# Coarser expert-weight hi/lo splitting, and sharing the hidden activation's high half between the Scalar and Vector engines in the expert loop

A Trainium2 kernel in raw Bass, reviewed for correctness before it was run.

## The reference

~~~python
import numpy as np
import jax
import jax.numpy as jnp
def _softmax(x, axis=-1):
    return jax.nn.softmax(x, axis=axis)
def _gelu(x):
    return jax.nn.gelu(x, approximate=True)
def _silu(x):
    return jax.nn.silu(x)
def _sigmoid(x):
    return jax.nn.sigmoid(x)
def _layernorm(x, axis=-1, eps=1e-05):
    m = jnp.mean(x, axis=axis, keepdims=True)
    v = jnp.var(x, axis=axis, keepdims=True)
    return (x - m) / jnp.sqrt(v + eps)
def _scatter_add(tgt, idx, src, axis=0):
    return tgt.at[idx].add(src)
def _segment_sum(src, seg, n):
    return jax.ops.segment_sum(src, seg, n)
kernel_name = 'mk_conv_attn_hybrid_d2_conv_nchw512_r2_9337fd'
def setup_inputs(seed: int=0):
    np.random.seed(seed)
    _w = jnp.asarray
    def _rec_inputs():
        import jax
        import jax.numpy as jnp
        _gk = jax.random.key(seed)
        x = 7.22e-05 + 1 * jax.random.normal(jax.random.fold_in(_gk, 1), (4, 256, 32, 32), jnp.float32)
        return x
    x = _rec_inputs()
    def _L0_conv_setup():
        import jax, jax.numpy as jnp
        import numpy as np
        NUM_GROUPS = 32
        EPS = 1e-05
        def _group_norm(x, weight, bias):
            b, c, h, w = x.shape
            xg = x.reshape(b, NUM_GROUPS, c // NUM_GROUPS, h, w)
            mean = jnp.mean(xg, axis=(2, 3, 4), keepdims=True)
            var = jnp.var(xg, axis=(2, 3, 4), keepdims=True)
            xg = (xg - mean) * jax.lax.rsqrt(var + EPS)
            xn = xg.reshape(b, c, h, w)
            return xn * weight[None, :, None, None] + bias[None, :, None, None]
        key = jax.random.key(seed)
        ks = jax.random.split(key, 4)
        C = 256
        x = jax.random.normal(ks[0], (4, C, 32, 32), dtype=jnp.float32)
        gn_weight = jnp.ones((C,), jnp.float32)
        gn_bias = jnp.zeros((C,), jnp.float32)
        qkv_w = jax.random.normal(ks[1], (3 * C, C), dtype=jnp.float32) / np.sqrt(C)
        qkv_b = jnp.zeros((3 * C,), jnp.float32)
        out_w = jax.random.normal(ks[2], (C, C), dtype=jnp.float32) / np.sqrt(C)
        out_b = jnp.zeros((C,), jnp.float32)
        return {'x': x, 'gn_weight': gn_weight, 'gn_bias': gn_bias, 'qkv_w': qkv_w, 'qkv_b': qkv_b, 'out_w': out_w, 'out_b': out_b}
    _L0_conv_all = _L0_conv_setup()
    _L0_conv_in = {k: v for k, v in _L0_conv_all.items() if k in ('gn_weight', 'gn_bias', 'qkv_w', 'qkv_b', 'out_w', 'out_b')}
    del _L0_conv_all
    def _L1_attn_setup():
        import jax, jax.numpy as jnp
        import numpy as np
        D = 256
        def _resmlp(x, W1, W2):
            return x + jax.nn.silu(x @ W1) @ W2
        key = jax.random.key(seed)
        ks = jax.random.split(key, 12)
        s = 1.0 / np.sqrt(D)
        mk = lambda k: jax.random.normal(k, (D, D), dtype=jnp.float32) * s
        return {'x': jax.random.normal(ks[0], (4, 2048, D), dtype=jnp.float32), 'qW1': mk(ks[1]), 'qW2': mk(ks[2]), 'kW1': mk(ks[3]), 'kW2': mk(ks[4]), 'vW1': mk(ks[5]), 'vW2': mk(ks[6]), 'aWq': mk(ks[7]), 'aWk': mk(ks[8]), 'aWv': mk(ks[9]), 'Wout': mk(ks[10])}
    _L1_attn_all = _L1_attn_setup()
    _L1_attn_in = {k: v for k, v in _L1_attn_all.items() if k in ('qW1', 'qW2', 'kW1', 'kW2', 'vW1', 'vW2', 'aWq', 'aWk', 'aWv', 'Wout')}
    del _L1_attn_all
    def _L1_ffn_setup():
        import jax, jax.numpy as jnp
        import numpy as np
        NUM_EXPERTS = 8
        TOP_K = 2
        LN_EPS = 1e-05
        def _layernorm(x, g, b):
            mu = jnp.mean(x, axis=-1, keepdims=True)
            var = jnp.mean(jnp.square(x - mu), axis=-1, keepdims=True)
            return (x - mu) * jax.lax.rsqrt(var + LN_EPS) * g + b
        key = jax.random.key(seed)
        ks = jax.random.split(key, 8)
        B, S, D, F, E = (8, 2048, 256, 1024, NUM_EXPERTS)
        return {'x': jax.random.normal(ks[0], (B, S, D), dtype=jnp.float32), 'gate_w': jax.random.normal(ks[1], (D, E), dtype=jnp.float32) * 0.02, 'w1': jax.random.normal(ks[2], (E, D, F), dtype=jnp.float32) * 0.02, 'b1': jnp.zeros((E, F), dtype=jnp.float32), 'w2': jax.random.normal(ks[3], (E, F, D), dtype=jnp.float32) * 0.02, 'b2': jnp.zeros((E, D), dtype=jnp.float32), 'ln_g': jnp.ones((D,), dtype=jnp.float32), 'ln_b': jnp.zeros((D,), dtype=jnp.float32)}
    _L1_ffn_all = _L1_ffn_setup()
    _L1_ffn_in = {k: v for k, v in _L1_ffn_all.items() if k in ('gate_w', 'w1', 'b1', 'w2', 'b2', 'ln_g', 'ln_b')}
    del _L1_ffn_all
    return {'x': x, 'L0_conv_gn_weight': _L0_conv_in['gn_weight'], 'L0_conv_gn_bias': _L0_conv_in['gn_bias'], 'L0_conv_qkv_w': _L0_conv_in['qkv_w'], 'L0_conv_qkv_b': _L0_conv_in['qkv_b'], 'L0_conv_out_w': _L0_conv_in['out_w'], 'L0_conv_out_b': _L0_conv_in['out_b'], 'L1_attn_qW1': _L1_attn_in['qW1'], 'L1_attn_qW2': _L1_attn_in['qW2'], 'L1_attn_kW1': _L1_attn_in['kW1'], 'L1_attn_kW2': _L1_attn_in['kW2'], 'L1_attn_vW1': _L1_attn_in['vW1'], 'L1_attn_vW2': _L1_attn_in['vW2'], 'L1_attn_aWq': _L1_attn_in['aWq'], 'L1_attn_aWk': _L1_attn_in['aWk'], 'L1_attn_aWv': _L1_attn_in['aWv'], 'L1_attn_Wout': _L1_attn_in['Wout'], 'L1_ffn_gate_w': _L1_ffn_in['gate_w'], 'L1_ffn_w1': _L1_ffn_in['w1'], 'L1_ffn_b1': _L1_ffn_in['b1'], 'L1_ffn_w2': _L1_ffn_in['w2'], 'L1_ffn_b2': _L1_ffn_in['b2'], 'L1_ffn_ln_g': _L1_ffn_in['ln_g'], 'L1_ffn_ln_b': _L1_ffn_in['ln_b']}
def reference(x, L0_conv_gn_weight, L0_conv_gn_bias, L0_conv_qkv_w, L0_conv_qkv_b, L0_conv_out_w, L0_conv_out_b, L1_attn_qW1, L1_attn_qW2, L1_attn_kW1, L1_attn_kW2, L1_attn_vW1, L1_attn_vW2, L1_attn_aWq, L1_attn_aWk, L1_attn_aWv, L1_attn_Wout, L1_ffn_gate_w, L1_ffn_w1, L1_ffn_b1, L1_ffn_w2, L1_ffn_b2, L1_ffn_ln_g, L1_ffn_ln_b):
    import jax
    import jax.numpy as jnp
    def _L0_conv_ref(x, gn_weight, gn_bias, qkv_w, qkv_b, out_w, out_b):
        import jax, jax.numpy as jnp
        import numpy as np
        NUM_GROUPS = 32
        EPS = 1e-05
        def _group_norm(x, weight, bias):
            b, c, h, w = x.shape
            xg = x.reshape(b, NUM_GROUPS, c // NUM_GROUPS, h, w)
            mean = jnp.mean(xg, axis=(2, 3, 4), keepdims=True)
            var = jnp.var(xg, axis=(2, 3, 4), keepdims=True)
            xg = (xg - mean) * jax.lax.rsqrt(var + EPS)
            xn = xg.reshape(b, c, h, w)
            return xn * weight[None, :, None, None] + bias[None, :, None, None]
        b, c, h, w = x.shape
        xn = _group_norm(x, gn_weight, gn_bias)
        qkv = jnp.einsum('bchw,oc->bohw', xn, qkv_w) + qkv_b[None, :, None, None]
        q, k, v = jnp.split(qkv, 3, axis=1)
        q = q.transpose(0, 2, 3, 1).reshape(b, h * w, c)
        k = k.reshape(b, c, h * w)
        v = v.transpose(0, 2, 3, 1).reshape(b, h * w, c)
        scores = jnp.einsum('bic,bcj->bij', q, k) * c ** (-0.5)
        attn = jax.nn.softmax(scores, axis=-1)
        out = jnp.einsum('bij,bjc->bic', attn, v)
        out = out.reshape(b, h, w, c).transpose(0, 3, 1, 2)
        out = jnp.einsum('bchw,oc->bohw', out, out_w) + out_b[None, :, None, None]
        return out + xn
    def _L1_attn_ref(x, qW1, qW2, kW1, kW2, vW1, vW2, aWq, aWk, aWv, Wout):
        import jax, jax.numpy as jnp
        import numpy as np
        D = 256
        def _resmlp(x, W1, W2):
            return x + jax.nn.silu(x @ W1) @ W2
        q = _resmlp(x, qW1, qW2) @ aWq
        k = _resmlp(x, kW1, kW2) @ aWk
        v = _resmlp(x, vW1, vW2) @ aWv
        attn = jnp.einsum('bqd,bkd->bqk', q, k)
        attn = jax.nn.softmax(attn, axis=1)
        out = jnp.einsum('bqk,bkd->bqd', attn, v)
        return out @ Wout
    def _L1_ffn_ref(x, gate_w, w1, b1, w2, b2, ln_g, ln_b):
        import jax, jax.numpy as jnp
        import numpy as np
        NUM_EXPERTS = 8
        TOP_K = 2
        LN_EPS = 1e-05
        def _layernorm(x, g, b):
            mu = jnp.mean(x, axis=-1, keepdims=True)
            var = jnp.mean(jnp.square(x - mu), axis=-1, keepdims=True)
            return (x - mu) * jax.lax.rsqrt(var + LN_EPS) * g + b
        B, S, D = x.shape
        E = gate_w.shape[1]
        x_norm = _layernorm(x, ln_g, ln_b)
        xf = x_norm.reshape(B * S, D)
        logits = xf @ gate_w
        probs = jax.nn.softmax(logits, axis=-1)
        dispatch_w, expert_idx = jax.lax.top_k(probs, TOP_K)
        combine = jnp.sum(jax.nn.one_hot(expert_idx, E, dtype=xf.dtype) * dispatch_w[..., None], axis=1)
        out = jnp.zeros_like(xf)
        for e in range(E):
            h = jax.nn.gelu(xf @ w1[e] + b1[e], approximate=False)
            y = h @ w2[e] + b2[e]
            out = out + combine[:, e:e + 1] * y
        return x + out.reshape(B, S, D)
    def _gn(v, G=32, eps=1e-05):
        B_, C_, H_, W_ = v.shape
        g = v.reshape(B_, G, C_ // G, H_, W_)
        m = jnp.mean(g, axis=(2, 3, 4), keepdims=True)
        s = jnp.var(g, axis=(2, 3, 4), keepdims=True)
        return ((g - m) / jnp.sqrt(s + eps)).reshape(v.shape)
    def _ln_c(v, eps=1e-06):
        m = jnp.mean(v, axis=1, keepdims=True)
        s = jnp.var(v, axis=1, keepdims=True)
        return (v - m) / jnp.sqrt(s + eps)
    def _ln_t(v, eps=1e-05):
        m = jnp.mean(v, axis=-1, keepdims=True)
        s = jnp.var(v, axis=-1, keepdims=True)
        return (v - m) / jnp.sqrt(s + eps)
    def _to_tokens(v):
        B_, C_, H_, W_ = v.shape
        return v.reshape(B_, C_, H_ * W_).transpose(0, 2, 1)
    def _from_tokens(t, like):
        B_, C_, H_, W_ = like.shape
        return t.transpose(0, 2, 1).reshape(B_, C_, H_, W_)
    x = _L0_conv_ref(x, L0_conv_gn_weight, L0_conv_gn_bias, L0_conv_qkv_w, L0_conv_qkv_b, L0_conv_out_w, L0_conv_out_b)
    t = _to_tokens(x)
    t = t + _L1_attn_ref(_ln_t(t), L1_attn_qW1, L1_attn_qW2, L1_attn_kW1, L1_attn_kW2, L1_attn_vW1, L1_attn_vW2, L1_attn_aWq, L1_attn_aWk, L1_attn_aWv, L1_attn_Wout)
    t = t + _L1_ffn_ref(_ln_t(t), L1_ffn_gate_w, L1_ffn_w1, L1_ffn_b1, L1_ffn_w2, L1_ffn_b2, L1_ffn_ln_g, L1_ffn_ln_b)
    x = _from_tokens(t, x)
    return x
_drawn_inputs = setup_inputs
def setup_inputs(seed=0):
    import zlib
    import numpy as np
    out = dict(_drawn_inputs(seed))
    spreads = {'L0_conv_gn_weight': (1.0, 0.2),
     'L0_conv_gn_bias': (0.0, 0.1),
     'L0_conv_qkv_b': (0.0, 0.1),
     'L0_conv_out_b': (0.0, 0.1),
     'L1_ffn_b1': (0.0, 0.8),
     'L1_ffn_b2': (0.0, 0.787),
     'L1_ffn_ln_g': (1.0, 0.6),
     'L1_ffn_ln_b': (0.0, 0.8)}
    factors = {'L1_ffn_gate_w': 4.202, 'L1_ffn_w1': 5.065, 'L1_ffn_w2': 4.727}
    for name, (base, spread) in spreads.items():
        noise = np.random.default_rng([zlib.crc32(name.encode()), seed]).standard_normal(out[name].shape)
        drawn = base * np.exp(spread * noise) if base else spread * noise
        out[name] = jnp.asarray(drawn.astype(out[name].dtype))
    for name, factor in factors.items():
        out[name] = (out[name] * factor).astype(out[name].dtype)
    return out
~~~

## The kernel before

This version passed the check below.

Parts that the change does not touch are left out, as marked.

~~~python
from contextlib import ExitStack
import concourse.bass as bass
from concourse import mybir
P = 128
ALU = mybir.AluOpType
ACT = mybir.ActivationFunctionType
AXX = mybir.AxisListType.X
F32 = mybir.dt.float32
F32R = mybir.dt.float32r
I32 = mybir.dt.int32
PASSES = ((0, 0), (0, 1), (1, 0))
Q1, K1, V1, AQ, AK, SQ, VO, VA, QA, KA, VB = range(11)
DIRECT = 5
def at(turn, per_turn, n):
    return turn * per_turn + n
def hybrid_block_kernel(nc, x, q_w, k_w, v_w, oT, q_b, v_b, out_b, gn, W1, W2T, a_qk, a_vT, Wout,
                        gate_w, w1, b1, w2, b2, ln_g, ln_b, out):
    B, C, T = x.shape
    KC = C // P
    NT = T // P
    HALF = 512
    NH = T // HALF
    TOK = B * T
    TILES = TOK // P
    E = gate_w.shape[1]
    FF = w1.shape[2]
    FC = FF // P
    GROUP = C // 32
    STEP = 256
    SUB = STEP // P
    STEPS = TOK * 2 // STEP + E
    PAIRS = STEPS // 2
    GN_EPS = LN_EPS = 1e-5
    SKIP = 2 * TOK
    CAP = TOK + STEP
    ROW = C + 16
    WEIGHT, NUMBER = C, C + E
    PAD = E * CAP
    A_STEPS = 12
    B_STEPS = STEPS - A_STEPS
    LOOP_AT = A_STEPS // 2
# ... lines 42 to 45 left out
    acc_d = nc.dram_tensor("acc_rows", (TOK, C), F32, kind="Internal").ap()
    sorted_d = nc.dram_tensor("sorted_rows", (PAD + STEP, ROW), F32, kind="Internal").ap()
# ... lines 48 to 51 left out
    with ctx:
        def psum(name, cols):
            return ctx.enter_context(nc.psum_tensor(name, [P, cols], F32))
        def sem(name):
            return ctx.enter_context(nc.semaphore(name))
        def sb(name, shape, dt=F32, scope=ctx):
            return scope.enter_context(nc.sbuf_tensor(name, shape, dt))
# ... lines 59 to 205 left out
        G, G_OLD = TILES // 4, (TILES - NT) // 4
# ... lines 207 to 217 left out
        S = {}
# ... lines 219 to 289 left out
        rows_free = signal("rows_free")
        tab_a = signal("tab_a")
        tab_b = signal("tab_b")
        pad_made = signal("pad_made")
        pad_in = signal("pad_in")
        w1_in = [signal(f"w1_in{n}") for n in range(2)]
        w2_in = [signal(f"w2_in{n}") for n in range(2)]
        b_in = [signal(f"b_in{n}") for n in range(2)]
        ws_act = signal("ws_act")
        ws_dve = signal("ws_dve")
        g_in = [signal(f"g_in{n}") for n in range(2)]
        noted = signal("noted")
        xt_mm = signal("xt_mm")
        xt_hi = signal("xt_hi")
        xt_lo = signal("xt_lo")
        h_mm = signal("h_mm")
        h_act = signal("h_act")
        h_hi = signal("h_hi")
        h_lo = signal("h_lo")
        y_mm = signal("y_mm")
        y_dve = signal("y_dve")
        y_act = signal("y_act")
# ... lines 312 to 318 left out
        def parts(kind, operand, half):
            return [(kind, operand, half, m) for m in range(KC)]
        R = (parts("u", 0, 0) + parts("u", 1, 0) + parts("p", 0, 0) + parts("p", 1, 0)
             + parts("u", 0, 1) + parts("u", 1, 1) + parts("u", 2, 0) + parts("p", 0, 1)
             + parts("u", 2, 1) + parts("p", 1, 1))
        R += [("v", 2, j, 0) for j in range(NT // 2)]
        RG = len(R)
        R_DVE = [sum(k != "v" for k, *_ in R[:g + 1]) for g in range(RG)]
        RD = R_DVE[-1]
        R_BANKS = (4, 5, 6, 7)
        TN_AT = 5
        H1_AT = 8
        GATE_AT = 10
        GATE_MM = {13 + n: range(2 * n, 2 * n + 2) for n in range(NT // 2)}
        GATE_READ = 17
        PE_GN = {14: 0, 18: 1}
        DVE_GN = {10: 0, 15: 1, 18: 2, 19: 3}
        GN_BANK = 1
        RANK_AT = 21
        RANK_BANK = 3
        CNT = NT * E
        EARLY = {4: (0, 1), 5: (2, 3), 6: (4, 5), 7: (6, 7)}
        W_AT = {0: (0,), 1: (1,), 3: (2,), 4: (3,), 5: (4,), 6: (5,), 7: (6, 7)}
        RESIDUAL_AT = {1: (0, 1), 2: (2, 3), 5: (4, 5), 6: (6, 7)}
        STATS_AT = {(0, 1): 0, (0, 3): 1}
        NORMAL_AT = {(0, 6): 0, (1, 1): 1}
        AFFINE_AT = {(1, 1): (0, 0), (1, 2): (0, 1), (1, 5): (1, 0), (1, 6): (1, 1)}
        TURN_AT = {(1, 5): 0, (2, 0): 1, (2, 3): 2, (2, 6): 3}
        COLUMNS_AT = {(2, 0): 0, (2, 3): 1, (2, 6): 2, (3, 1): 3}
        GATE_TILES_AT = {(3, 2): (0, 1), (3, 3): (2, 3), (3, 4): (4, 5), (3, 5): (6, 7)}
        READ_AT = (3, 7)
        TOPS_AT = {(4, 0): (0, 1, 2), (4, 1): (3, 4, 5), (4, 2): (6, 7)}
        CHOOSE_AT = (4, 3)
        RANKS_AT = (4, 5)
        EXP_AT = (4, 7)
        SLOTS_AT = (5, 0)
        WEIGH_AT = (5, 1)
        TABLE_AT = {(5, 2): 0, (5, 4): 1, (5, 6): 2, (9, 2): 3}
        ROWS_AT = {5: (0,), 6: (1, 2, 3), 7: (4, 5), 8: (6, 7)}
        STREAM_AT = {(4, 0): 0, (4, 2): 1, (5, 1): 2, (5, 5): 3, (6, 1): 4, (6, 5): 5, (7, 1): 6, (7, 5): 7}
        PADS_AT = {6: (0, 1), 7: (2, 3, 4), 9: (5, 6, 7, 8)}
        ROWS_OUT_AT = 8
        OUT_FIRST = 3
        FOLDS = (SQ, VO, VA, QA, KA, VB)
        FOLD_BANK = (4, 5, 4, 5, 6, 7)
        FOLD_AT = (1, 2, 5, 6, 7, 8)
        HI_AT = (3, 4, 6, 7, 8, 9)
        block = ctx.enter_context(nc.Block())
        PJ = 8
        def is_live(eng, i):
            return eng.If(eng.value_load(live[0:1, bass.ds(i, 1)], min_val=0, max_val=1) == 1)
        def final_step(eng):
            return eng.value_load(last_step[0:1, 0:1], min_val=STEPS - E - 1, max_val=STEPS - 1)
        def lanes(a):
            return a[:, :].rearrange("p (i n) -> p i n", n=2)
        A_IN = 8 * 16
        B_IN = 14 * 16
        @block.sync
        def _(sp):
# ... lines 378 to 398 left out
            def image(b, first, last):
                if not last:
                    sp.wait_ge(av_mm, at(b, NT, NT))
                    sp.sem_inc(sp_held, 1)
                    sp.dma_start(xn[:, :, :], x_d[b + 1] if isinstance(b, int) else
                                 x_d[bass.ds(b + 1, 1)].rearrange("b p k t -> (b p) k t")
                                 ).then_inc(x_in, 16)
            def rows_of(b):
                sp.wait_ge(r_ready, at(b, NT, NT))
                sp.sem_inc(sp_held, 1)
                sp.dma_start(acc_t[:, bass.ds(b * NT, NT), :], r_out[:, :, :]).then_inc(tok_out, 16)
            image(0, True, False)
# ... lines 411 to 414 left out
            sp.wait_ge(r_mm, B * RG)
            sp.wait_ge(tab_a, 1)
            def weights(n, e):
                sp.dma_start(w1r[:, n, :].rearrange("p (k f) -> p k f", k=KC),
                             w1_d[bass.ds(e, 1)].rearrange("e p k f -> (e p) k f")).then_inc(w1_in[n], 16)
                sp.dma_start(w2r[:, n, :].rearrange("p (f c) -> p f c", f=FC),
                             w2_d[bass.ds(e, 1)].rearrange("e p f c -> (e p) f c")).then_inc(w2_in[n], 16)
            def no_weights(n, u):
                sp.wait_ge(w1_in[n], at(u, 16, 0))
                sp.sem_inc(w1_in[n], 16)
                sp.wait_ge(w2_in[n], at(u, 16, 0))
                sp.sem_inc(w2_in[n], 16)
            def biases(n, e):
                sp.dma_start(b1t[:, n, :], b1[bass.ds(e, 1)].rearrange("e p f -> (e p) f")
                             ).then_inc(b_in[n], 16)
                sp.dma_start(b2t[:, n, :], b2[bass.ds(e, 1), :].to_broadcast((P, C))).then_inc(b_in[n], 16)
            def gather(s, n, first):
                if not first:
                    sp.wait_ge(xt_mm, at(s, 1, -1))
                    sp.sem_inc(sp_held, 1)
                    sp.wait_ge(noted, at(s, 2, -2))
                    sp.sem_inc(sp_held, 1)
                row = sp.value_load(row_of[0:1, bass.ds(s, 1)], min_val=0, max_val=PAD)
                sp.dma_start(xg[:, n, :, :], sorted_d[bass.ds(row, STEP), :].rearrange("(h p) c -> p h c", p=P)
                             ).then_inc(g_in[n], 16)
            def expert(s):
                return sp.value_load(expert_of[0:1, bass.ds(s, 1)], min_val=0, max_val=E - 1)
            def load_weights(s, n, u):
                sp.wait_ge(ws_act, at(s, 8, -8))
                sp.sem_inc(sp_held, 1)
                sp.wait_ge(ws_dve, at(s, 8, -8))
                sp.sem_inc(sp_held, 1)
                with sp.If(sp.value_load(fresh[0:1, bass.ds(s, 1)], min_val=0, max_val=1) == 1):
                    weights(n, expert(s))
                with sp.Else():
                    no_weights(n, u)
            def load_biases(s, n):
                sp.wait_ge(h_act, at(s, FC, -FC))
                sp.sem_inc(sp_held, 1)
                sp.wait_ge(y_dve, at(s, 1, -1))
                sp.sem_inc(sp_held, 1)
                biases(n, expert(s))
            weights(0, expert(0))
            biases(0, expert(0))
            sp.wait_ge(rows_free, B)
            gather(0, 0, True)
# ... lines 461 to 463 left out
            def steps(i):
                for n in range(2):
                    s = i * 2 + n
                    unrolled = isinstance(i, int)
                    if unrolled and s == A_STEPS - 2:
                        sp.wait_ge(tab_b, 1)
                    load_weights(s + 2, n, i + 1)
                    if unrolled and s == A_STEPS - 2:
                        sp.wait_ge(pad_in, (E + 1) * 16)
                        sp.wait_ge(rows_in, B * NT * 2 * 16)
                    gather(s + 2, n, False)
                    if not (unrolled and s == 0):
                        load_biases(s + 1, 1 - n)
                    if unrolled:
                        if s in PADS_AT:
                            write_pads(PADS_AT[s])
                        if s == ROWS_OUT_AT:
                            rows_of(B - 1)
            def write_pads(experts):
                sp.wait_ge(tab_b, 1)
                sp.wait_ge(pad_made, 2)
                for e in experts:
                    at_row = sp.value_load(pad_at[0:1, e:e + 1], min_val=0, max_val=PAD - STEP) if e < E else PAD
                    sp.dma_start(sorted_d[bass.ds(at_row, STEP), :].rearrange("(h p) c -> p h c", p=P),
                                 pad_row[:, :].unsqueeze(1).to_broadcast((P, SUB, ROW))).then_inc(pad_in, 16)
            for i in range(LOOP_AT):
                steps(i)
            with sp.Fori(LOOP_AT, PAIRS) as i:
                with is_live(sp, i):
                    steps(i)
            sp.wait_ge(tab_b, 2)
            sp.wait_ge(tok_out, (B + 1) * 16)
            def rows_read(groups):
# ... lines 497 to 506 left out
            sp.wait_ge(added, at(old, SUB * 16, 0))
            sp.sem_inc(sp_held, 1)
            rows_read(range(G_OLD))
            tokens_out(range(OUT_FIRST))
            s_end = final_step(sp)
            sp.wait_ge(added, at(s_end, SUB * 16, SUB * 16))
            sp.sem_inc(sp_held, 1)
            rows_read(range(G_OLD, G))
            tokens_out(range(OUT_FIRST, G))
            for n in range(2):
                sp.wait_ge(g_in[n], at(s_end, 8, 24))
                sp.sem_inc(sp_held, 1)
            sp.wait_ge(b_in[0], at(s_end, 16, 48))
            sp.sem_inc(sp_held, 1)
            sp.wait_ge(o_out, G * 16)
        @block.gpsimd
        def _(pool):
# ... lines 524 to 635 left out
            def steps(i):
                for n in range(2):
# ... lines 638 to 640 left out
                    if isinstance(i, int):
                        if s + 1 in ROWS_AT:
                            send_rows(B - 1, ROWS_AT[s + 1])
            pool.wait_ge(tab_a, 1)
            note_step(0, 0, 0)
            note_step(1, 1, 0)
# ... lines 647 to 652 left out
            for i in range(LOOP_AT):
                if i == LOOP_AT - 1:
                    pool.wait_ge(tab_b, 1)
                steps(i)
            pool.wait_ge(tok_out, (B + 1) * 16)
# ... lines 658 to 661 left out
        def _(act):
# ... lines 663 to 667 left out
            def folded_hi(n):
                act.wait_ge(w_fold, FOLD_AT[n])
                if FOLDS[n] == VA:
                    a.copy(raw_vo[:, :], bank(FOLD_BANK[n])).then_inc(vo_ready, 1)
                a.copy(flat_h[:, FOLDS[n], :], bank(FOLD_BANK[n])).then_inc(w_hi, 1)
            def norm_hi(b, k):
                act.wait_ge(xn_done, at(b, KC, k + 1))
                a.copy(xs[0][:, k, :], xn[:, k, :]).then_inc(xn_hi, 1)
            def stream(b, j):
                if j % 4 == 0:
# ... lines 678 to 680 left out
                a.activation(r_out[:, j, :], t1[:, j, :], ACT.Identity,
                             bias=tl_nb[:, 0, j:j + 1], scale=tl_s[:, j:j + 1]).then_inc(r_ready, 1)
            def normal(b, h):
                act.wait_ge(tl_out, at(b, 6, 3 * h + 3))
# ... lines 685 to 697 left out
            def image(b, first, last):
                def w(s, per, n):
                    act.wait_ge(s, at(b, per, n))
                def project_hi(gi):
                    w(pj_mm, PJ, gi + 1)
                    if gi < 4:
                        n, m = gi // 2, gi % 2
                        a.activation(qs[0][:, m, n * HALF:(n + 1) * HALF], bank(gi), ACT.Identity,
                                     bias=s_bias[:, m:m + 1]).then_inc(pj_hi, 1)
                    else:
                        j = gi - 4
                        a.copy(vs[0][:, 2 * j:2 * j + 2, :].rearrange("p j c -> p (j c)"),
                               bank(gi)).then_inc(pj_hi, 1)
                def exp1(i):
# ... lines 712 to 714 left out
                    a.activation(prob[:, i % 2, :], bank(2 * (i % 2), count=2), ACT.Exp,
                                 bias=neg_max[:, i:i + 1], accum_out=row_sum[:, i:i + 1]).then_inc(p_exp, 1)
                def hi1(i):
                    w(pt_mm, NT, i + 1)
                    if i >= 2:
                        w(av_mm, NT, i - 1)
                    a.copy(pr[0][:, i % 2, :], bank(4, count=2)).then_inc(pt_hi, 1)
                def hi_tn(h):
                    w(tn_mm, 2, h + 1)
                    a.copy(xs[0][:, :, h * HALF:(h + 1) * HALF],
                           bank(2 * h, count=2).rearrange("p (k t) -> p k t", k=KC)).then_inc(tn_hi, 1)
                if first:
# ... lines 727 to 732 left out
                if first:
                    act.wait_ge(wb_in, B_IN)
                    a.copy(flat_h[:, 0:DIRECT, :], raw[:, 4:4 + DIRECT, :]).then_inc(w_hi, 1)
                else:
                    hi1(0)
                exp1(1)
# ... lines 739 to 753 left out
                def exp2(i):
# ... lines 755 to 757 left out
                    a.activation(prob[:, i % 2, :], bank(2 * (i % 2), count=2), ACT.Exp,
                                 bias=neg_max[:, i:i + 1], accum_out=row_sum[:, i:i + 1]).then_inc(p2_exp, 1)
                def hi2(i):
                    w(p2_exp, NT, i + 1)
                    if i >= 2:
                        w(av2_mm, NT, i - 1)
                    a.copy(pr[0][:, i % 2, :], prob[:, i % 2, :]).then_inc(p2_hi, 1)
                n_u = 0
                for gi, (kind, o, n, m) in enumerate(R):
# ... lines 767 to 774 left out
                    elif kind == "p":
                        a.copy((qs, ks)[o][0][:, m, n * HALF:(n + 1) * HALF], src).then_inc(r_act, 1)
                    else:
                        a.copy(v32[:, 2 * n:2 * n + 2, :].rearrange("p j c -> p (j c)"), src).then_inc(r_act, 1)
                    if gi == RG - 3:
                        exp2(0)
# ... lines 781 to 783 left out
                    if gi == TN_AT - 1:
                        hi_tn(1)
                    if not first and gi in (GATE_AT, GATE_AT + 1):
                        gate_columns(b - 1, gi - GATE_AT)
                for i in range(NT):
                    if i > 0:
                        exp2(i)
                        hi2(i)
                    if not last and i in (2, 3):
                        norm_hi(b + 1, i - 2)
                    if last:
                        for piece in EARLY.get(i, ()):
                            w_piece(0, 0, 0, piece)
            def w_piece(s, n, u, f):
                first = isinstance(s, int) and s < 2
                if f % 4 == 0:
                    act.wait_ge((w1_in, w2_in)[f // 4][n], at(u, 16, 16))
                    if not first:
                        act.wait_ge((h_mm, y_mm)[f // 4], at(s, FC, -FC))
                c = slice(f % 4 * 512, (f % 4 + 1) * 512)
                hi = (w1s, w2s)[f // 4][n][0][:, :, :].rearrange("p a b -> p (a b)")
                a.copy(hi[:, c], (w1r, w2r)[f // 4][:, n, c]).then_inc(ws_act, 1)
            for k in range(KC):
                norm_hi(0, k)
            folded_hi(0)
            folded_hi(1)
            image(0, True, False)
            with act.Fori(1, B - 1) as b:
                image(b, False, False)
            image(B - 1, False, True)
            def x_hi(s, n):
                act.wait_ge(xt_mm, at(s, 1, 1))
                at_bank = 0 if isinstance(s, int) and s == 0 else 6
                a.copy(xt[n][0][:, :, :].rearrange("p k t -> p (k t)"), bank(at_bank)).then_inc(xt_hi, 1)
            def columns(q):
                h, k = divmod(q, KC)
                act.wait_ge(xf_mm, 2 * (B - 1) + q + 1)
                a.copy(xfT[:, k, h * HALF:(h + 1) * HALF], bank(7)).then_inc(xf_col, 1)
            x_hi(0, 0)
            def on(s, f):
                if (s, f) in NORMAL_AT:
                    normal(B - 1, NORMAL_AT[s, f])
                if (s, f) in STREAM_AT:
                    stream(B - 1, STREAM_AT[s, f])
                if (s, f) in COLUMNS_AT:
                    columns(COLUMNS_AT[s, f])
                if (s, f) == EXP_AT:
                    route_exp(B - 1)
            def fresh_at(s):
                return act.value_load(fresh[0:1, bass.ds(s, 1)], min_val=0, max_val=1) == 1
            def steps(i):
                for n in range(2):
                    s = i * 2 + n
                    act.wait_ge(b_in[n], at(i, 32, 32))
                    if isinstance(i, int):
                        chunks(i, n, True)
                    else:
                        with act.If(fresh_at(s + 1)):
                            chunks(i, n, True)
                        with act.Else():
                            act.wait_ge(ws_act, at(s, 8, 8))
                            act.sem_inc(ws_act, 8)
                            chunks(i, n, False)
            def chunks(i, n, split):
                s = i * 2 + n
                new = isinstance(i, int) and i == 0
                for f in range(FC):
                    gi = n * FC + f
                    act.wait_ge(h_mm, at(i, 2 * FC, gi + 1))
                    if not (new and gi < 4):
                        act.wait_ge(h_lo, at(i, 2 * FC, gi - 3))
                    a.activation(h32[:, gi % 4, :], bank(gi % 4, STEP), ACT.Gelu,
                                 bias=b1t[:, n, f:f + 1]).then_inc(h_act, 1)
                    if split:
                        w_piece(s + 1, 1 - n, (i if n == 0 else i + 1), f)
                    if f == 2:
                        x_hi(s + 1, 1 - n)
                    if f == 3 and not (new and n == 0):
                        y_scale(s - 1, 1 - n, new)
                    if isinstance(i, int):
                        on(s, f)
            def y_scale(s, n, first):
                act.wait_ge(y_dve, at(s, 1, 1))
                act.wait_ge(noted, at(s, 2, 2))
                if not first:
                    act.wait_ge(y_free, at(s, 1, 0))
                for h in range(SUB):
                    ins = a.activation(y_w[:, n, h, :], y_b[:, h, :], ACT.Copy,
                                       scale=now_w[:, n, h:h + 1])
                ins.then_inc(y_act, 1)
            for i in range(LOOP_AT):
                steps(i)
            act.wait_ge(tab_b, 1)
            with act.Fori(LOOP_AT, PAIRS) as i:
                with is_live(act, i):
                    steps(i)
            s_end = final_step(act)
            y_scale(s_end, 1, False)
            for gi in range(G):
                act.wait_ge(o_mm, gi + 1)
                a.copy(cols_out[:, gi, 0, :], bank(2 * (gi % 2))).then_inc(o_act, 1)
        @block.vector
        def _(dve):
            v = nc.vector
            count = [0]
            before_turn = [0]
            def step(ins):
                count[0] += 1
# ... lines 892 to 908 left out
            def group_stats(b, at_bank, part):
# ... lines 910 to 928 left out
                elif part == 2:
                    w(gn_mm, 2, 2)
                    v.scalar_tensor_tensor(gn_var[:, :], bank(at_bank)[:, 8:8 + KC], GN_EPS, gn_avg[:, :, 1],
                                           ALU.add, ALU.add).then_inc(gn_pow_in, 1)
                else:
                    w(gn_pow_out, 1, 1)
                    step(v.tensor_tensor(gn_s[:, :], gn_r[:, :], gn_aff[:, 0:KC], ALU.mult))
# ... lines 936 to 947 left out
            def tail_add(b, h):
                dve.wait_ge(av2_mm, at(b, NT, NT))
                for m in (2 * h, 2 * h + 1):
                    j = slice(2 * m, 2 * m + 2)
                    ins = v.tensor_tensor(t1[:, j, :].rearrange("p j c -> p (j c)"), bank(4 + m),
                                          tok[:, j, :].rearrange("p j c -> p (j c)"), ALU.add)
# ... lines 954 to 1054 left out
            SHIFT = STEP.bit_length() - 1
# ... lines 1056 to 1070 left out
            def table_a2():
# ... lines 1072 to 1081 left out
                step(v.tensor_scalar(share[:, :], starts[:, :], float(A_STEPS), None, ALU.min))
                v.memset(spare[:, :], 0.0).then_inc(tab_a, 1)
                settle()
                step(v.scalar_tensor_tensor(share[:, :], ends_a[:, :], float(A_STEPS), share[:, :],
# ... lines 1086 to 1117 left out
            def table_b3():
# ... lines 1119 to 1134 left out
                settle()
                v.memset(spare[:, :], 0.0).then_inc(tab_b, 1)
            def table_old():
                n = slice(A_STEPS, STEPS)
# ... lines 1139 to 1157 left out
                settle()
                v.tensor_scalar(old_steps[:, :], limit[:, :], float(A_STEPS), None, ALU.max).then_inc(tab_b, 1)
            def image(b, first, last):
                def w(s, per, n):
# ... lines 1162 to 1252 left out
                for gi, (kind, o, n, m) in enumerate(R):
                    if kind != "v":
                        w(r_act, RG, gi + 1)
                    c = slice(n * HALF, (n + 1) * HALF)
                    if kind == "u":
                        dst = us[o % 2]
# ... lines 1259 to 1310 left out
                for i in range(NT):
# ... lines 1312 to 1315 left out
                    if i + 2 < NT:
                        max2(i + 2)
                    if last:
                        if i == 0:
                            table_a1()
                        if i == 1:
                            table_a2()
                        for piece in EARLY.get(i, ()):
                            w_piece(0, 0, 0, piece)
                    if not last:
                        if i in (1, 2):
                            group_apply(b + 1, i - 1)
                        if i in (3, 4):
                            group_lo(b + 1, i - 3)
            def w_piece(s, n, u, f):
                dve.wait_ge(ws_act, at(s, 8, f + 1))
                c = slice(f % 4 * 512, (f % 4 + 1) * 512)
                hi, lo = [a[:, :, :].rearrange("p a b -> p (a b)") for a in (w1s, w2s)[f // 4][n]]
                v.tensor_tensor(lo[:, c], (w1r, w2r)[f // 4][:, n, c], hi[:, c].bitcast(F32),
                                ALU.subtract).then_inc(ws_dve, 1)
            for part in range(3):
                group_stats(0, 3, part)
            dve.wait_ge(wa_in, A_IN)
            group_stats(0, 3, 3)
            for k in range(KC):
                group_apply(0, k)
            bias_columns()
            for k in range(KC):
                group_lo(0, k)
            folded_lo(0)
            dve.wait_ge(w_fold, 3)
            v.tensor_copy(s_bias[:, :], bank(6)[:, 0:KC]).then_inc(w_lo, 1)
            folded_lo(1)
            dve.wait_ge(w_fold, 4)
# ... lines 1350 to 1361 left out
            def x_lo(s, n):
                dve.wait_ge(xt_hi, at(s, 1, 1))
                at_bank = 0 if isinstance(s, int) and s == 0 else 6
                v.tensor_tensor(xt[n][1][:, :, :].rearrange("p k t -> p (k t)"), bank(at_bank),
                                xt[n][0][:, :, :].rearrange("p k t -> p (k t)").bitcast(F32),
                                ALU.subtract).then_inc(xt_lo, 1)
            def y_bias(s, n, first):
                dve.wait_ge(y_mm, at(s, FC, FC))
                if not first:
                    dve.wait_ge(y_act, at(s, 1, 0))
# ... lines 1372 to 1394 left out
                    (table_b1, table_b2, table_b3, table_old)[TABLE_AT[s, f]]()
            def fresh_at(s):
                return dve.value_load(fresh[0:1, bass.ds(s, 1)], min_val=0, max_val=1) == 1
            def steps(i):
                for n in range(2):
                    s = i * 2 + n
                    dve.wait_ge(b_in[n], at(i, 32, 32))
                    if isinstance(i, int) and s == 0:
                        chunks(i, n, True)
                    else:
                        saved = count[0]
                        with dve.If(fresh_at(s + 1)):
                            chunks(i, n, True)
                        count[0] = saved
                        with dve.Else():
                            dve.wait_ge(ws_dve, at(s, 8, 8))
                            dve.sem_inc(ws_dve, 8)
                            chunks(i, n, False)
            def chunks(i, n, split):
                s = i * 2 + n
                new = isinstance(i, int) and i == 0
                for f in range(FC):
                    gi = n * FC + f
                    dve.wait_ge(h_act, at(i, 2 * FC, gi + 1))
                    if not (new and n == 0):
                        dve.wait_ge(y_mm, at(i, 2 * FC, gi + 1 - FC))
                    v.tensor_copy(hs[0][:, f, :], h32[:, gi % 4, :]).then_inc(h_hi, 1)
                    dve.wait_ge(h_hi, at(i, 2 * FC, gi + 1))
                    v.tensor_tensor(hs[1][:, f, :], h32[:, gi % 4, :], hs[0][:, f, :].bitcast(F32),
                                    ALU.subtract).then_inc(h_lo, 1)
                    if f == 1 and not (new and n == 0):
                        y_bias(s - 1, 1 - n, new)
                    if split:
                        for piece in W_AT.get(f, ()):
                            w_piece(s + 1, 1 - n, (i if n == 0 else i + 1), piece)
                    if f == 2:
                        x_lo(s + 1, 1 - n)
                    if isinstance(i, int):
                        on(s, f)
            for i in range(LOOP_AT):
                if i == LOOP_AT - 1:
                    dve.wait_ge(tab_b, 1)
                steps(i)
            with dve.Fori(LOOP_AT, PAIRS) as i:
                with is_live(dve, i):
                    steps(i)
# ... lines 1441 to 1446 left out
        def _(pe):
            t = nc.tensor
            def three(out, left, right, first=True, last=True, **more):
                for n, (l, r) in enumerate(PASSES):
                    ins = t.matmul(out, left[l], right[r], start=first and n == 0, stop=last and n == 2, **more)
                return ins
            def weight(slot, k, m):
                return [w[:, slot, k, m * P:(m + 1) * P] for w in (wh, wl)]
            def weight_row(slot, k):
                return [w[:, slot, k, :] for w in (wh, wl)]
            def fold(n, left, right):
                for m in range(KC):
# ... lines 1459 to 1462 left out
            def group_average(b, at_bank, part):
                pe.wait_ge(gn_stat, at(b, 2, part + 1))
                if part == 0:
                    t.matmul(bank(at_bank)[:, 0:2 * KC], same_group[:, :],
                             gn_mv[:, :, :].rearrange("p k s -> p (k s)"),
                             start=True, stop=True).then_inc(gn_mm, 1)
                else:
                    t.matmul(bank(at_bank)[:, 8:8 + KC], same_group[:, :], gn_d2[:, :],
                             start=True, stop=True).then_inc(gn_mm, 1)
# ... lines 1472 to 1669 left out
            def x_turn(s, n, u):
                pe.wait_ge(g_in[n], at(u, 16, 16))
                new = isinstance(s, int)
                if not (new and s == 0):
                    pe.wait_ge(xt_lo, at(s, 1, 0))
                if new and s == 1:
                    pe.wait_ge(added2, 2 * B)
                for k in range(KC):
                    for h in range(SUB):
                        ins = t.transpose(bank(0 if new and s == 0 else 6)[:, k * STEP + h * P:k * STEP + (h + 1) * P],
                                          xg[:, n, h, k * P:(k + 1) * P], ident[:, :])
                ins.then_inc(xt_mm, 1)
# ... lines 1682 to 1693 left out
            pe.wait_ge(vb_ready, KC)
            for k in range(KC):
                ins = t.matmul(bank(7, C), vb_wide[:, k, :], raw[:, 3, k * C:(k + 1) * C],
                               start=(k == 0), stop=(k == KC - 1))
            ins.then_inc(w_fold, 1)
            pe.wait_ge(w_lo, 1)
            image(0, True, False)
            with pe.Fori(1, B - 1) as b:
                image(b, False, False)
            image(B - 1, False, True)
            def first_product(i, s, n, f, new):
                gi = n * FC + f
                if f == 0:
                    pe.wait_ge(xt_lo, at(s, 1, 1))
                if f == 0:
                    pe.wait_ge(ws_dve, at(s, 8, 4))
                if not (new and gi < 4):
                    pe.wait_ge(h_act, at(i, 2 * FC, gi - 3))
                for k in range(KC):
                    ins = three(bank(gi % 4, STEP), [a[:, k, f * P:(f + 1) * P] for a in w1s[n % 2]],
                                [a[:, k, :] for a in xt[n % 2]], k == 0, k == KC - 1)
                ins.then_inc(h_mm, 1)
            def second_product(i, s, n, f, new):
                gi = n * FC + f
                pe.wait_ge(h_lo, at(i, 2 * FC, gi + 1))
                if f % 2 == 0:
                    pe.wait_ge(ws_dve, at(s, 8, 5 + f // 2))
                if f == 0:
                    if new:
                        pe.wait_ge(added2, 2 * (B - 1) + 1 + n)
                    else:
                        pe.wait_ge(y_dve, at(s, 1, -1))
                for h in range(SUB):
                    ins = three(bank(4 + n)[:, h * C:(h + 1) * C], [a[:, f, h * P:(h + 1) * P] for a in hs],
                                [a[:, f, :] for a in w2s[n]], f == 0 and h == 0, f == FC - 1,
                                skip_group_check=True)
                ins.then_inc(y_mm, 1)
            def turn_q(q):
                h, k = divmod(q, KC)
                pe.wait_ge(xf_ready, NT * (B - 1) + 4 * h + 4)
                if q:
                    pe.wait_ge(xf_col, 2 * (B - 1) + q)
# ... lines 1736 to 1753 left out
            AHEAD = 3
            for f in range(AHEAD):
                first_product(0, 0, 0, f, True)
            def steps(i):
                new = isinstance(i, int) and i == 0
                for gi in range(2 * FC):
                    n, f = gi // FC, gi % FC
                    s = i * 2 + n
                    if isinstance(i, int):
                        on(s, f)
                    if f == (2 if isinstance(i, int) and s == 0 else 1):
                        x_turn(s + 1, 1 - n, (i if n == 0 else i + 1))
                    ahead = gi + AHEAD
                    na, fa = ahead // FC, ahead % FC
                    first_product(i, i * 2 + na, na, fa, new)
                    second_product(i, s, n, f, new)
            for i in range(LOOP_AT):
                steps(i)
            pe.wait_ge(tab_b, 1)
            with pe.Fori(LOOP_AT, PAIRS) as i:
                with is_live(pe, i):
                    steps(i)
            pe.wait_ge(h_act, at(final_step(pe), FC, FC))
            for gi in range(G):
                pe.wait_ge(r_in[gi], 16)
# ... lines 1779 to 1786 left out
CONSTANTS = 7
R_CONSTANTS = 19
OWN_IMAGE = 117
def kernel(**inputs):
# ... lines 1791 to 1795 left out
    B, C, H, W = x.shape
# ... lines 1797 to 1799 left out
    E, F = a["L1_ffn_b1"].shape
# ... lines 1801 to 1817 left out
    for name, v in args.items():
        v = np.ascontiguousarray(v)
        arrays[f"in_{name}"] = v
        aps[name] = nc.dram_tensor(f"in_{name}", v.shape, mybir.dt.from_np(v.dtype), kind="ExternalInput").ap()
    aps["out"] = nc.dram_tensor("out_tokens", (B, C, H * W), F32, kind="ExternalOutput").ap()
# ... lines 1823 to 1826 left out
~~~

## The change

The change relieves the Vector engine in the mixture-of-experts loop. Weight splitting goes from eight 512-column pieces per step to four 1024-column pieces, and the Scalar engine now skips it in unrolled steps whose weights are not fresh. For a chosen set of chunks (`twice`), the Scalar engine evaluates Gelu a second time straight into the rounded operand `hs[0]`, so the Vector engine only has to form the low half. The chunk sets differ by case to balance the two engines.

~~~diff
--- before.py
+++ after.py
@@ -336,10 +336,15 @@
         GN_BANK = 1
         RANK_AT = 21
         RANK_BANK = 3
         CNT = NT * E
-        EARLY = {4: (0, 1), 5: (2, 3), 6: (4, 5), 7: (6, 7)}
-        W_AT = {0: (0,), 1: (1,), 3: (2,), 4: (3,), 5: (4,), 6: (5,), 7: (6, 7)}
+        EARLY = {4: (0,), 5: (1,), 6: (2,), 7: (3,)}
+        PIECES = 4
+        WIDE = KC * FF * 2 // PIECES
+        HI_PIECE_AT = {0: 0, 1: 1, 4: 2, 6: 3}
+        def twice(f, split, unrolled):
+            return f in ((2, 5, 7) if split else range(FC) if unrolled else (1, 3, 5, 7))
+        W_AT = {0: (0,), 2: (1,), 4: (2,), 6: (3,)}
         RESIDUAL_AT = {1: (0, 1), 2: (2, 3), 5: (4, 5), 6: (6, 7)}
         STATS_AT = {(0, 1): 0, (0, 3): 1}
         NORMAL_AT = {(0, 6): 0, (1, 1): 1}
         AFFINE_AT = {(1, 1): (0, 0), (1, 2): (0, 1), (1, 5): (1, 0), (1, 6): (1, 1)}
@@ -439,11 +444,11 @@
                              ).then_inc(g_in[n], 16)
             def expert(s):
                 return sp.value_load(expert_of[0:1, bass.ds(s, 1)], min_val=0, max_val=E - 1)
             def load_weights(s, n, u):
-                sp.wait_ge(ws_act, at(s, 8, -8))
+                sp.wait_ge(ws_act, at(s, PIECES, -PIECES))
                 sp.sem_inc(sp_held, 1)
-                sp.wait_ge(ws_dve, at(s, 8, -8))
+                sp.wait_ge(ws_dve, at(s, PIECES, -PIECES))
                 sp.sem_inc(sp_held, 1)
                 with sp.If(sp.value_load(fresh[0:1, bass.ds(s, 1)], min_val=0, max_val=1) == 1):
                     weights(n, expert(s))
                 with sp.Else():
@@ -795,15 +800,16 @@
                         for piece in EARLY.get(i, ()):
                             w_piece(0, 0, 0, piece)
             def w_piece(s, n, u, f):
                 first = isinstance(s, int) and s < 2
-                if f % 4 == 0:
-                    act.wait_ge((w1_in, w2_in)[f // 4][n], at(u, 16, 16))
+                m, q = divmod(f, PIECES // 2)
+                if q == 0:
+                    act.wait_ge((w1_in, w2_in)[m][n], at(u, 16, 16))
                     if not first:
-                        act.wait_ge((h_mm, y_mm)[f // 4], at(s, FC, -FC))
-                c = slice(f % 4 * 512, (f % 4 + 1) * 512)
-                hi = (w1s, w2s)[f // 4][n][0][:, :, :].rearrange("p a b -> p (a b)")
-                a.copy(hi[:, c], (w1r, w2r)[f // 4][:, n, c]).then_inc(ws_act, 1)
+                        act.wait_ge((h_mm, y_mm)[m], at(s, FC, -FC))
+                c = slice(q * WIDE, (q + 1) * WIDE)
+                hi = (w1s, w2s)[m][n][0][:, :, :].rearrange("p a b -> p (a b)")
+                a.copy(hi[:, c], (w1r, w2r)[m][:, n, c]).then_inc(ws_act, 1)
             for k in range(KC):
                 norm_hi(0, k)
             folded_hi(0)
             folded_hi(1)
@@ -834,16 +840,16 @@
             def steps(i):
                 for n in range(2):
                     s = i * 2 + n
                     act.wait_ge(b_in[n], at(i, 32, 32))
-                    if isinstance(i, int):
+                    if isinstance(i, int) and s == 0:
                         chunks(i, n, True)
                     else:
                         with act.If(fresh_at(s + 1)):
                             chunks(i, n, True)
                         with act.Else():
-                            act.wait_ge(ws_act, at(s, 8, 8))
-                            act.sem_inc(ws_act, 8)
+                            act.wait_ge(ws_act, at(s, PIECES, PIECES))
+                            act.sem_inc(ws_act, PIECES)
                             chunks(i, n, False)
             def chunks(i, n, split):
                 s = i * 2 + n
                 new = isinstance(i, int) and i == 0
@@ -851,12 +857,17 @@
                     gi = n * FC + f
                     act.wait_ge(h_mm, at(i, 2 * FC, gi + 1))
                     if not (new and gi < 4):
                         act.wait_ge(h_lo, at(i, 2 * FC, gi - 3))
+                    if twice(f, split, isinstance(i, int)):
+                        if not (new and n == 0):
+                            act.wait_ge(y_mm, at(i, 2 * FC, gi + 1 - FC))
+                        a.activation(hs[0][:, f, :], bank(gi % 4, STEP), ACT.Gelu,
+                                     bias=b1t[:, n, f:f + 1]).then_inc(h_hi, 1)
                     a.activation(h32[:, gi % 4, :], bank(gi % 4, STEP), ACT.Gelu,
                                  bias=b1t[:, n, f:f + 1]).then_inc(h_act, 1)
-                    if split:
-                        w_piece(s + 1, 1 - n, (i if n == 0 else i + 1), f)
+                    if split and f in HI_PIECE_AT:
+                        w_piece(s + 1, 1 - n, (i if n == 0 else i + 1), HI_PIECE_AT[f])
                     if f == 2:
                         x_hi(s + 1, 1 - n)
                     if f == 3 and not (new and n == 0):
                         y_scale(s - 1, 1 - n, new)
@@ -870,11 +881,13 @@
                 for h in range(SUB):
                     ins = a.activation(y_w[:, n, h, :], y_b[:, h, :], ACT.Copy,
                                        scale=now_w[:, n, h:h + 1])
                 ins.then_inc(y_act, 1)
+            act.wait_ge(tab_a, 1)
             for i in range(LOOP_AT):
+                if i == LOOP_AT - 1:
+                    act.wait_ge(tab_b, 1)
                 steps(i)
-            act.wait_ge(tab_b, 1)
             with act.Fori(LOOP_AT, PAIRS) as i:
                 with is_live(act, i):
                     steps(i)
             s_end = final_step(act)
@@ -1327,12 +1340,13 @@
                             group_apply(b + 1, i - 1)
                         if i in (3, 4):
                             group_lo(b + 1, i - 3)
             def w_piece(s, n, u, f):
-                dve.wait_ge(ws_act, at(s, 8, f + 1))
-                c = slice(f % 4 * 512, (f % 4 + 1) * 512)
-                hi, lo = [a[:, :, :].rearrange("p a b -> p (a b)") for a in (w1s, w2s)[f // 4][n]]
-                v.tensor_tensor(lo[:, c], (w1r, w2r)[f // 4][:, n, c], hi[:, c].bitcast(F32),
+                m, q = divmod(f, PIECES // 2)
+                dve.wait_ge(ws_act, at(s, PIECES, f + 1))
+                c = slice(q * WIDE, (q + 1) * WIDE)
+                hi, lo = [a[:, :, :].rearrange("p a b -> p (a b)") for a in (w1s, w2s)[m][n]]
+                v.tensor_tensor(lo[:, c], (w1r, w2r)[m][:, n, c], hi[:, c].bitcast(F32),
                                 ALU.subtract).then_inc(ws_dve, 1)
             for part in range(3):
                 group_stats(0, 3, part)
             dve.wait_ge(wa_in, A_IN)
@@ -1406,10 +1420,10 @@
                         with dve.If(fresh_at(s + 1)):
                             chunks(i, n, True)
                         count[0] = saved
                         with dve.Else():
-                            dve.wait_ge(ws_dve, at(s, 8, 8))
-                            dve.sem_inc(ws_dve, 8)
+                            dve.wait_ge(ws_dve, at(s, PIECES, PIECES))
+                            dve.sem_inc(ws_dve, PIECES)
                             chunks(i, n, False)
             def chunks(i, n, split):
                 s = i * 2 + n
                 new = isinstance(i, int) and i == 0
@@ -1417,9 +1431,10 @@
                     gi = n * FC + f
                     dve.wait_ge(h_act, at(i, 2 * FC, gi + 1))
                     if not (new and n == 0):
                         dve.wait_ge(y_mm, at(i, 2 * FC, gi + 1 - FC))
-                    v.tensor_copy(hs[0][:, f, :], h32[:, gi % 4, :]).then_inc(h_hi, 1)
+                    if not twice(f, split, isinstance(i, int)):
+                        v.tensor_copy(hs[0][:, f, :], h32[:, gi % 4, :]).then_inc(h_hi, 1)
                     dve.wait_ge(h_hi, at(i, 2 * FC, gi + 1))
                     v.tensor_tensor(hs[1][:, f, :], h32[:, gi % 4, :], hs[0][:, f, :].bitcast(F32),
                                     ALU.subtract).then_inc(h_lo, 1)
                     if f == 1 and not (new and n == 0):
@@ -1705,9 +1720,9 @@
                 gi = n * FC + f
                 if f == 0:
                     pe.wait_ge(xt_lo, at(s, 1, 1))
                 if f == 0:
-                    pe.wait_ge(ws_dve, at(s, 8, 4))
+                    pe.wait_ge(ws_dve, at(s, PIECES, PIECES // 2))
                 if not (new and gi < 4):
                     pe.wait_ge(h_act, at(i, 2 * FC, gi - 3))
                 for k in range(KC):
                     ins = three(bank(gi % 4, STEP), [a[:, k, f * P:(f + 1) * P] for a in w1s[n % 2]],
@@ -1715,10 +1730,10 @@
                 ins.then_inc(h_mm, 1)
             def second_product(i, s, n, f, new):
                 gi = n * FC + f
                 pe.wait_ge(h_lo, at(i, 2 * FC, gi + 1))
-                if f % 2 == 0:
-                    pe.wait_ge(ws_dve, at(s, 8, 5 + f // 2))
+                if f % 4 == 0:
+                    pe.wait_ge(ws_dve, at(s, PIECES, PIECES // 2 + 1 + f // 4))
                 if f == 0:
                     if new:
                         pe.wait_ge(added2, 2 * (B - 1) + 1 + n)
                     else:
~~~

## The check

The check is the build for the chip, then a run in the instruction-level simulator with its race detector on. The run must end, and the outputs must be finite and agree with the reference within bounds. The ways it can end:

A. it passes
B. a data race: two accesses to the same memory (SBUF, PSUM or DRAM) that nothing orders, a PSUM bank conflict among them
C. a semaphore race: a wait that different increments can meet, or an increment or clear that is not ordered with a wait and can change what the wait sees
D. deadlock or hang: instructions wait on each other for ever, whether the build finds the cycle, the simulator stops, or the run times out
E. NaN or inf turns up in an output or on the way
F. wrong values: finite, but they differ from the reference by more than the check allows
G. a read of memory that was never written or still holds another tile's data, or an access out of bounds
H. the build refuses the kernel: no space, an operand or instruction that the hardware rules do not allow, or a check of the builder such as low-precision accumulation
I. the chip stops the program with an error

## The review, before the run

**Piece counts (safe).** `WIDE = 2*1024*2//4 = 1024`, so two pieces cover the 2048 columns of each of `w1r` and `w2r`. ACT makes pieces 0–3 at f = 0, 1, 4, 6, and DVE follows at f = 0, 2, 4, 6. `EARLY` supplies four pieces for step 0. Every user of `ws_act` and `ws_dve` now counts by `PIECES`, including both Else branches, which add 4.

PE waits for 4s+2 before the first product. It waits for 4s+3 at f=0 and 4s+4 at f=4 of the second product. A w2 piece holds four 256-column chunks, so `f % 4 == 0` is the right place.

**Weight reuse (safe).** ACT overwrites `w1s` only after `h_mm` reaches 8s, and `w2s` only after `y_mm` reaches 8s. SP refills the raw buffers after 4(s'-1) on both counters.

**Fresh table (safe as far as shown).** ACT now reads `fresh` in unrolled steps behind `act.wait_ge(tab_a, 1)`. It waits for `tab_b` before pair 5, the first to read entry 12. DVE already reads it under the same limits. Both engines choose `split` from the same entry, so `twice` agrees between them.

**Progress (safe).** ACT's new wait `y_mm >= gi+1-FC` concerns a second product that PE issues before first product `gi`. The h_mm wait just above it already lies later in PE order. Pieces for step s+1 are ready by DVE f=2, and PE asks for them at its turn 5. No cycle was found.

**Bias and PSUM reuse (safe).** Both activations precede `h_act` in ACT's order, and `h_act` releases the bank and the bias.

**hs[0] and h_hi (least trust).** `h_hi` used to be raised by DVE alone. Now ACT raises it for `twice` chunks and DVE for the others. The only visible wait is `dve.wait_ge(h_hi, at(i, 2 * FC, gi + 1))`, which treats the total as if chunks finished in order.

What holds ACT back is `act.wait_ge(h_lo, at(i, 2 * FC, gi - 3))`, which lets it run ahead of DVE by up to three unfinished chunks. For the first four chunks even that wait is absent.

- Step 0, split, set (2,5,7): PE issues three first products up front, so ACT can reach f=2 without needing `h_lo`. Its `.then_inc(h_hi, 1)` is unordered with DVE's copies for f=0 and f=1. DVE's wait for 1 after copying chunk 0 can therefore be met by ACT's chunk-2 increment.
- At f=5 ACT needs only `h_lo >= 2`. DVE may still be at f=3, where its wait for 4 can be met by chunk 5 instead of its own copy.
- Loop, no split, set (1,3,5,7): ACT's f=1 increment can meet DVE's f=0 wait for 1, counted from the trip's base. Little ACT work separates them there.
- Unrolled, no split: all eight come from ACT in order, which is safe taken alone.

When the wrong increment meets the wait, `v.tensor_tensor(hs[1][:, f, :], ...)` can read `hs[0][:, f, :]` before the Vector engine's own copy has landed. The Trainium skill's Vector engine page says program order with its drain does not make a same-engine read-after-write safe. The wait on `h_hi` is the only thing ordering this pair.

Nothing else orders the increments. `h_act` runs from ACT to DVE, the `y_mm` wait concerns the previous step, and the `h_lo` wait is four chunks late. Elsewhere a second incrementer waits for earlier counts first, as in `sp.wait_ge(w1_in[n], ...)` before `sp.sem_inc`. Here it does not. A semaphore per engine, or a wait on `h_hi >= gi` in ACT, would be needed.

A detector that checks which increments can satisfy a wait reports this as a semaphore race. One that follows only the taken order might see a data race on `hs[0]`, or nothing if simulated timing stays in order.

**Numerics (safe).** Both Gelu evaluations use the same inputs, so the low half is still the rounding residue. The rounded output format is already written by ACT elsewhere.

Chances: A 11%, B 14%, C 68%, D 3%, E 0.5%, F 1.5%, G 1%, H 0.8%, I 0.2%.

Forecast: C

## The result

The version failed with a semaphore race.

~~~text
SemaphoreRace: Activation (I-3169) increments semaphore 189:h_hi from 1 to 2 and is not ordered after DVE (I-6483)'s wait for it >= 1, which can be met by DVE (I-6481) (incremented it to 1) and also by this update: on hardware the wait may pass after either.
~~~

## The repair

A later version passed the same check. Against the failing version:

~~~diff
--- before.py
+++ after.py
@@ -856,19 +856,19 @@
                 for f in range(FC):
                     gi = n * FC + f
                     act.wait_ge(h_mm, at(i, 2 * FC, gi + 1))
                     if not (new and gi < 4):
                         act.wait_ge(h_lo, at(i, 2 * FC, gi - 3))
                     if twice(f, split, isinstance(i, int)):
                         if not (new and n == 0):
                             act.wait_ge(y_mm, at(i, 2 * FC, gi + 1 - FC))
                         a.activation(hs[0][:, f, :], bank(gi % 4, STEP), ACT.Gelu,
-                                     bias=b1t[:, n, f:f + 1]).then_inc(h_hi, 1)
+                                     bias=b1t[:, n, f:f + 1])
                     a.activation(h32[:, gi % 4, :], bank(gi % 4, STEP), ACT.Gelu,
                                  bias=b1t[:, n, f:f + 1]).then_inc(h_act, 1)
                     if split and f in HI_PIECE_AT:
                         w_piece(s + 1, 1 - n, (i if n == 0 else i + 1), HI_PIECE_AT[f])
                     if f == 2:
                         x_hi(s + 1, 1 - n)
                     if f == 3 and not (new and n == 0):
                         y_scale(s - 1, 1 - n, new)
                     if isinstance(i, int):
@@ -1426,19 +1426,21 @@
                             chunks(i, n, False)
             def chunks(i, n, split):
                 s = i * 2 + n
                 new = isinstance(i, int) and i == 0
                 for f in range(FC):
                     gi = n * FC + f
                     dve.wait_ge(h_act, at(i, 2 * FC, gi + 1))
                     if not (new and n == 0):
                         dve.wait_ge(y_mm, at(i, 2 * FC, gi + 1 - FC))
-                    if not twice(f, split, isinstance(i, int)):
+                    if twice(f, split, isinstance(i, int)):
+                        dve.sem_inc(h_hi, 1)
+                    else:
                         v.tensor_copy(hs[0][:, f, :], h32[:, gi % 4, :]).then_inc(h_hi, 1)
                     dve.wait_ge(h_hi, at(i, 2 * FC, gi + 1))
                     v.tensor_tensor(hs[1][:, f, :], h32[:, gi % 4, :], hs[0][:, f, :].bitcast(F32),
                                     ALU.subtract).then_inc(h_lo, 1)
                     if f == 1 and not (new and n == 0):
                         y_bias(s - 1, 1 - n, new)
                     if split:
                         for piece in W_AT.get(f, ()):
                             w_piece(s + 1, 1 - n, (i if n == 0 else i + 1), piece)
~~~

## Which parts matter

Each of these was run through the same check:

- only the part of the repair at lines 865 to 865 (from `bias=b1t[:, n, f:f + 1]).then_inc(h_hi, 1)`) of the failing version: deadlocked ("DeadlockException: Deadlock detected! / simulate(): machine quiescent with 58 timeline(s) still parked — deadlock: /   core 0 I-12099: parked on DeviceAcquire { device: Engine { engine: PE, component: WAIT_STAGE }, role: OTHER, parts: DeviceParts { mask: 65535, mode: 0 } }")
- only the part of the repair at lines 1435 to 1435 (from `if not twice(f, split, isinstance(i, int)):`) of the failing version: failed with a semaphore race, as before

## Why

**The fault.** `h_hi` counts finished high halves. Before the change only DVE raised it in the printed code. The change adds a second producer on ACT: `a.activation(hs[0][:, f, :], bank(gi % 4, STEP), ACT.Gelu, ... ).then_inc(h_hi, 1)` for chunks in `twice`. DVE still copies and increments for the others, and still waits by position: `dve.wait_ge(h_hi, at(i, 2 * FC, gi + 1))`. That wait is meaningful only if chunks raise the count in chunk order, and where a step mixes the two engines nothing in the printed code makes them do so.

**How the message comes about.** A wait for 1 has only one solution, i = 0 and gi = 0, so it is step 0, chunk 0. That step runs `chunks(i, n, True)`, so its `twice` set is (2, 5, 7). DVE's chunk-0 copy supplies the proper increment.

ACT's first `h_hi` increment is at f = 2. Before it ACT needs `h_mm` at 3, and PE issues three first products up front. The `h_lo` wait is skipped because `new and gi < 4`, and the new `y_mm` wait is skipped because `new and n == 0`. The pieces ACT makes at f = 0 and 1 do not wait for DVE's chunk 0. So ACT's increment is not ordered after DVE's wait for 1 and could be what meets it. The checker reports exactly this.

The printed values add something. DVE raised the count to 1 and ACT raised it from 1 to 2, so in that run ACT's increment came before DVE's chunk-1 copy raised it. From then on, chunk 1's wait for 2 no longer proved that its own copy had landed.

**The repair.** It has two parts. ACT drops `.then_inc(h_hi, 1)`. DVE, for a `twice` chunk, does `dve.sem_inc(h_hi, 1)` where it would otherwise have copied.

All `h_hi` increments in the printed code then come from DVE. Each is followed by a wait for the count it produces, so no later one can meet an earlier wait.

The data in `hs[0]` written by ACT is ordered by the existing `dve.wait_ge(h_act, at(i, 2 * FC, gi + 1))`. The `h32` activation that raises `h_act` stands after the `hs[0]` activation in ACT's order. ACT's own `h_hi` increment was therefore not needed to protect that data. The `sem_inc` only keeps the count aligned. This cures the fault rather than hiding it: the copied chunks again have a wait that only their copy can meet.

**Both parts are needed.** With only the ACT part, the run deadlocked. In step 0, DVE's copies at f = 0 and 1 bring `h_hi` to 2, and DVE then waits for 3 at f = 2. ACT no longer raises it. DVE's next copy, f = 3, stands after that wait in DVE's own code, so DVE blocks itself. `h_lo` stays at 2. PE's `second_product` for gi = 2 waits for `h_lo` at 3, before PE issues first product 6, and ACT then waits for `h_mm` at 7. The tool names a parked PE instruction but not which wait it is, so this chain is counted from the code.

With only the DVE part, the race stayed, because ACT's increments were still there.

The rest of the change has nothing to do with this failure: `PIECES`, `WIDE`, `HI_PIECE_AT`, the `fresh_at` branch on ACT and the `tab_a` and `tab_b` waits. The repair leaves them alone and the version passes.

**Not settled.** The tool message shows one finding. The same pattern in the other `twice` sets, such as (1, 3, 5, 7) in the loop, was not separately shown. Whether values would have come out wrong is not run.

## On a chip

Probably harmful: with the wait met by the other engine's increment, `v.tensor_tensor(hs[1][:, f, :], ...)` can start before the copy into `hs[0][:, f, :]` has landed and form a wrong low half, with no error raised. This rests on the code and on the Trainium skill's "VectorE: DVE Perf Modes", which reports measured stale reads between consecutive DVE operations with no semaphore; harm in this kernel was not run.

## The review in hindsight

The forecast was right, and the deciding step matches the tool message: "DVE's wait for 1 after copying chunk 0 can therefore be met by ACT's chunk-2 increment." It was reached by asking which engines raise `h_hi`, then listing what holds ACT back at f = 2 in step 0 and finding that the `h_lo` wait is skipped there.

The review also chose correctly between B and C: as it said, a detector that checks which increments can satisfy a wait reports this as a semaphore race.

Its remedies, "A semaphore per engine, or a wait on `h_hi >= gi` in ACT", were not run. It noted that "`h_act` runs from ACT to DVE" without drawing the consequence: that wait already covers ACT's write to `hs[0]`. ACT's `h_hi` increment could therefore go, provided DVE raises the count instead, which is the repair.

## What to carry to other kernels

When work counted by one semaphore is shared out between two engines, check every wait on that count against every engine that raises it: a threshold that means "my item is done" holds only if increments come in item order. Look hardest at the first trip, where reuse waits are skipped and one engine can run ahead. If another semaphore already orders the second engine's data, keep the count on one engine. Move the increment to that engine, behind its wait on the other semaphore, rather than just deleting it: deletion alone deadlocked here.
